# A change to a kernel

A Trainium2 kernel in raw Bass. Each change is traced through the code before it is run; then its result is given, and at the end why.

## The inputs

The reference program's inputs, by name, type and shape:

~~~text
x: float32 [8, 128, 256]
fside_S2_0: float32 [128]
ctx_2048: float32 [8, 128, 256]
L0_attn_Wq: float32 [256, 256]
L0_attn_bq: float32 [256]
L0_attn_Bq: float32 [16, 256]
L0_attn_Aq: float32 [256, 16]
L0_attn_Wk: float32 [256, 256]
L0_attn_bk: float32 [256]
L0_attn_Bk: float32 [16, 256]
L0_attn_Ak: float32 [256, 16]
L0_attn_Wv: float32 [256, 256]
L0_attn_bv: float32 [256]
L0_attn_Bv: float32 [16, 256]
L0_attn_Av: float32 [256, 16]
L0_attn_Wo: float32 [256, 256]
L0_attn_bo: float32 [256]
L0_attn_Bo: float32 [16, 256]
L0_attn_Ao: float32 [256, 16]
L0_xattn_k: float32 [16, 256]
L0_ffn_wg: float32 [256, 8]
L0_ffn_w1: float32 [8, 128, 256]
L0_ffn_w2: float32 [8, 256, 128]
~~~

## The kernel

This version passes the check below. Parts that the changes do not touch are left out, as marked.

~~~python
from contextlib import ExitStack
import concourse.bass as bass
from concourse import mybir
F32 = mybir.dt.float32
F32R = mybir.dt.float32r
I32 = mybir.dt.int32
ALU = mybir.AluOpType
ACT = mybir.ActivationFunctionType
AX = mybir.AxisListType
B = 8
S = 128
# ... lines 12 to 19 stand in the diff
NH = 16
CH = S // NH
E, TOP, HID = 8, 4, 128
EPS = 1e-5
NEWTON = 3
NEWTON_OPS = 1 + 4 * NEWTON
MATS = 4
Q, K, V, O = range(MATS)
# ... lines 28 to 32 left out
HID_BUFS = 4
ROOT_AT = 4, 6, 7
WARM = 13
AHEAD = 2
# ... lines 37 to 43 stand in the diff
            return stack.enter_context(nc.sbuf_tensor(name, shape, dt))
        def sem(name):
            return stack.enter_context(nc.semaphore(name))
        x_sb = sb("x_sb", [S, B, D])
        xT_sb = sb("xT_sb", [128, 2, C, S])
        ctx_r = sb("ctx_r", [S, B, D])
        ctx_c = sb("ctx_c", [128, B, C, S])
        w_sb = sb("w_sb", [128, MATS, C, D])
# ... lines 52 to 54 left out
        bqk_sb = sb("bqk_sb", [128, 2, C])
        bvo_sb = sb("bvo_sb", [128, 2, D])
# ... lines 57 to 59 left out
        ffn_hi = sb("ffn_hi", [128, FFN_W], F32R)
        ffn_lo = sb("ffn_lo", [128, FFN_W], F32R)
        wg_sb = sb("wg_sb", [128, C, E])
# ... lines 63 to 82 stand in the diff
        x2 = x_sb
        stats = sb("stats", [S, HB, 6])
        moments = sb("moments", [S, HB, 2])
# ... lines 86 to 93 left out
        vT = sb("vT", [128, B, C, S])
        skip_ctx = sb("skip_ctx", [S, B, D])
# ... lines 96 to 102 stand in the diff
        above = sb("above", [S, B, E * E])
        ties = sb("ties", [S, B, E * E])
        rank = sb("rank", [S, B, E])
        chosen = sb("chosen", [S, B, E])
        top = sb("top", [S, B])
# ... lines 108 to 119 stand in the diff
        ps_hidden, ps_expert = bank[3:5], [*bank[0:3], bank[5]]
        ps_gates = ps_expert[3], ps_turn[0]
        ld_w, ld_lora, ld_small, ld_const = [sem("ld_wqk"), sem("ld_wvo")], sem("ld_lora"), sem("ld_small"), sem("ld_const")
        ld_x, ld_ctx_rows, ld_ctx_cols = sem("ld_x"), sem("ld_ctx_rows"), sem("ld_ctx_cols")
        ld_wg, ld_ffn = sem("ld_wg"), sem("ld_ffn")
        ld_xT = [sem("ld_xT0"), sem("ld_xT1")]
        ld_toep = [sem(f"ld_toep{i}") for i in range(TOEP_SLOTS)]
        stored = sem("stored")
        lora_done, w_ready, cleared, xb_ready = sem("lora_done"), sem("w_ready"), sem("cleared"), sem("xb_ready")
# ... lines 129 to 138 stand in the diff
        offset_mult, offset_ready, offset_here = sem("offset_mult"), sem("offset_ready"), sem("offset_here")
        rooted = sem("rooted")
        vT_done, vT_ready, gated_ready, blocks_done, direct_ready, base_ready = (
            sem("vT_done"), sem("vT_ready"), sem("gated_ready"), sem("blocks_done"), sem("direct_ready"),
            sem("base_ready"))
        kv_ready, conv_done, z_ready, mixT_ready = sem("kv_ready"), sem("conv_done"), sem("z_ready"), sem("mixT_ready")
        mix_done, x2_summed, x2_ready = sem("mix_done"), sem("x2_summed"), sem("x2_ready")
# ... lines 146 to 148 left out
        w_hi_ready, w_lo_ready, x2T_split, h_split, skip_ready = (
# ... lines 150 to 160 left out
        def _(sp):
# ... lines 162 to 164 left out
            sp.dma_start(xT_sb[:, 0], xT[0]).then_inc(ld_xT[0], 16)
            sp.dma_start(w_sb[:, V:], WT[:, V:]).then_inc(ld_w[1], 16)
            sp.dma_start(xT_sb[:, 1], xT[1]).then_inc(ld_xT[1], 16)
            sp.dma_start(ctx_r[:], ctx_rows.rearrange("b s d -> s b d")).then_inc(ld_ctx_rows, 16)
            sp.dma_start(x_sb[:], x.rearrange("b s d -> s b d")).then_inc(ld_x, 16)
            sp.dma_start(ctx_c[:], ctx_cols).then_inc(ld_ctx_cols, 16)
            for u in range(TOEP_SLOTS):
# ... lines 172 to 182 stand in the diff
                with sp.Fori(TOEP_SLOTS if n == 0 else 0, NH - TOEP_SLOTS + 1, TOEP_SLOTS) as i:
                    for u in range(TOEP_SLOTS):
                        sp.wait_ge(conv_done, NH * n + i + u - TOEP_SLOTS + 1)
                        sp.dma_start(toep_sb[:, u], toep[bass.ds(i + u, 1)].rearrange("o p k m -> (o p) k m")
                                     ).then_inc(ld_toep[u], 16)
            with sp.Fori(0, B) as b:
                sp.wait_ge(final_ready, b + 1)
                sp.dma_start(out[bass.ds(b, 1)].rearrange("o s d -> (o s) d"),
                             final[:, bass.ds(b, 1), :].rearrange("s o d -> s (o d)")).then_inc(stored, 16)
            sp.wait_ge(stored, 16 * B)
        @block.scalar
        def _(act):
            act.dma_start(const_sb[:], consts).then_inc(ld_const, 16)
# ... lines 196 to 259 stand in the diff
            vT_out(B - 1)
            for part in range(W_PARTS // 2 + 1, W_PARTS):
                weights_hi(part, 1)
            def x2_norm(n):
                act.wait_ge(offset_ready if n == 0 else offset_here, 1)
                for q in range(HB):
                    nc.scalar.activation(x2[:, HB * n + q], x2[:, HB * n + q], ACT.Identity, bias=offset[:, q:q + 1],
                                         scale=rstd[:, q:q + 1]).then_inc(x2_ready, 1)
# ... lines 268 to 303 left out
        def _(pool):
            nc.gpsimd.memset(vz[:], 0.0).then_inc(cleared, 1)
# ... lines 306 to 318 stand in the diff
                if 0 in steps:
                    pool.wait_ge(guessed, call + 1)
                    nc.gpsimd.tensor_tensor(hv, v, minus_half[:, 0:n], ALU.mult).then_inc(newton, 1)
                for k in steps:
                    at = done + 1 + 4 * k
                    pool.wait_ge(newton, at)
                    nc.gpsimd.tensor_tensor(a, y, y, ALU.mult).then_inc(newton, 1)
                    pool.wait_ge(newton, at + 1)
                    nc.gpsimd.tensor_tensor(a, a, hv, ALU.mult).then_inc(newton, 1)
                    pool.wait_ge(newton, at + 2)
                    nc.gpsimd.tensor_tensor(a, a, three_halves[:, 0:n], ALU.add).then_inc(newton, 1)
                    pool.wait_ge(newton, at + 3)
                    nc.gpsimd.tensor_tensor(y, y, a, ALU.mult).then_inc(newton, 1)
            def row_offset(call):
                pool.wait_ge(newton, NEWTON_OPS * (call + 1))
                nc.gpsimd.tensor_tensor(offset[:], moments[:, :, 0], rstd[:], ALU.mult).then_inc(offset_mult, 1)
                pool.wait_ge(offset_mult, 1)
# ... lines 336 to 344 stand in the diff
                    pool.wait_ge(conv_done, k - CONV_BUFS + 1)
                shape = [128, HB * C, CH, CH]
                at = lambda t: t[:, half(n), :, bass.ds(CH * h, CH)].rearrange("p b c i -> p (b c) i")
                nc.gpsimd.tensor_tensor(
# ... lines 349 to 407 stand in the diff
            with pool.Fori(8, NH - 3, CONV_BUFS) as i:
                for u in range(CONV_BUFS):
                    products(0, i + u, u)
            base(B - 1, 1)
            pool.wait_ge(vT_ready, B)
            with pool.Fori(0, NH // CONV_BUFS - 1) as i:
# ... lines 414 to 421 left out
            def split_x2T(pair):
                pool.wait_ge(x2T_ready, 4 * (pair // 2) + 3 + pair % 2)
                at = lambda t: t[:, :, 2 * S * pair:2 * S * (pair + 1)]
# ... lines 425 to 450 left out
        def _(dve):
            def row(t, b):
                return t[:, bass.ds(b, 1), :].rearrange("p o d -> p (o d)")
            def statistics(rows, here=False, at=0):
                n = len(rows)
                cols = slice(at, at + n)
                dve.drain()
                for u, r in enumerate(rows):
                    nc.vector.bn_stats(stats[:, at + u], r)
                dve.drain()
                for u in range(n):
                    nc.vector.bn_aggr(moments[:, at + u], stats[:, at + u])
                dve.drain()
                v, y = nw_v[:, cols], rstd[:, cols]
                nc.vector.tensor_scalar(v, moments[:, cols, 1], EPS, None, ALU.add)
                if here:
                    nc.vector.tensor_scalar(nw_h[:, cols], moments[:, cols, 1], EPS, -0.5, ALU.add, ALU.mult)
                dve.drain()
                first_guess = nc.vector.tensor_scalar(y.bitcast(I32), v.bitcast(I32), -0.5, float(0x5F3759DF), ALU.mult,
                                                      ALU.add)
                if not here:
                    first_guess.then_inc(guessed, 1)
# ... lines 473 to 486 left out
            def layernorm(call, rows, outs, ready, at=0):
                if call is not None:
                    dve.wait_ge(newton, NEWTON_OPS * (call + 1))
                for u, (r, o) in enumerate(zip(rows, outs)):
                    nc.vector.tensor_scalar(o, r, moments[:, at + u, 0:1], rstd[:, at + u:at + u + 1], ALU.subtract,
                                            ALU.mult).then_inc(ready, 1)
            nc.vector.memset(warm[:], 0.0).then_inc(warm_ready, 1)
            def add_lora(m):
                dve.wait_ge(ld_w[m // 2], 16)
                dve.wait_ge(lora_done, m + 1)
                nc.vector.scalar_tensor_tensor(
                    out=w_sb[:, m].rearrange("p c d -> p (c d)"), in0=ps_lora[m][:], scalar=LORA,
                    in1=w_sb[:, m].rearrange("p c d -> p (c d)"), op0=ALU.mult, op1=ALU.add).then_inc(w_ready, 1)
            def v_out(b, slot):
                dve.wait_ge(v_done, b + 1)
                for e in range(2):
# ... lines 503 to 526 stand in the diff
            def direct_out(b):
# ... lines 528 to 569 stand in the diff
                    dve.wait_ge(mixT_ready, k - 1)
                nc.vector.tensor_tensor(
                    z[:, par % 2].rearrange("p (m i j) -> p m i j", i=CH, j=CH),
                    ps_conv[par][:].rearrange("p (m i j) -> p m i j", i=CH, j=CH),
                    ctx_c[:, half(n), :, bass.ds(CH * h, CH)].rearrange("p b c i -> p (b c) i").unsqueeze(3)
                    .to_broadcast([128, HB * C, CH, CH]), ALU.mult).then_inc(z_ready, 1)
            def gather(n, h, k, par):
                dve.wait_ge(z_ready, k + 1)
                nc.vector.tensor_reduce(
                    mixT[:, half(n), :, bass.ds(CH * h, CH)].rearrange("p b c i -> p (b c) i"),
                    z[:, par % 2].rearrange("p (m i j) -> p m j i", i=CH, j=CH), AX.X, ALU.add).then_inc(mixT_ready, 1)
            def two_heads(n, h, u):
                k = NH * n + h
                first = isinstance(k, int) and k == 0
                query(n, h, k, u, first)
# ... lines 585 to 599 stand in the diff
            with dve.Fori(2 * CONV_BUFS, NH - 3, CONV_BUFS) as i:
                two_heads(0, i, 0)
                two_heads(0, i + 2, 2)
            def x2_sum(pair):
                dve.wait_ge(mix_done, pair + 1)
                for b in (2 * pair, 2 * pair + 1):
                    dve.wait_ge(base_ready, b + 1)
# ... lines 607 to 718 left out
        def _(pe):
            mm = nc.tensor.matmul
            turn_block = nc.tensor.transpose
            pe.wait_ge(warm_ready, 1)
            for _ in range(WARM):
                mm(bank[0][:, 0:S], warm[:], warm[:], start=True, stop=True)
            pe.wait_ge(ld_lora, 32)
            def lora(m):
                for c in range(C):
# ... lines 728 to 787 stand in the diff
                last.then_inc(vT_done, 1)
            def convolve(k, slot, first=False):
                pe.wait_ge(ld_toep[slot], 4 * (k - slot) + 16)
                pe.wait_ge(kv_ready, k + 1)
                if not first:
                    pe.wait_ge(z_ready, k - CONV_BUFS + 1)
                near, far = toep_sb[:, slot, 0], toep_sb[:, slot, 1]
                chunk = lambda t, c: t.rearrange("p (b c n) -> p b c n", b=HB, c=C)[:, :, c]
                mm(ps_conv[slot][:], near, kv[:, slot], start=True, stop=False)
                mm(chunk(ps_conv[slot][:], 1), far, chunk(kv[:, slot], 0), start=False, stop=True).then_inc(conv_done, 1)
# ... lines 798 to 862 stand in the diff
                    convolve(i + u, u)
            def turn_mix(pair):
                for b in (2 * pair, 2 * pair + 1):
                    for c in range(C):
                        at = (b % 2) * D + c * 128
                        last = turn_block(ps_turn[b // 2 % 2][:, at:at + 128], mixT[:, b, c], ident)
                last.then_inc(mix_done, 1)
            def turn_x2(n):
                for b in range(HB * n, HB * n + HB):
                    pe.wait_ge(x2_ready, b + 1)
                    for c in range(C):
                        at = (b % 2) * D + c * 128
# ... lines 875 to 903 left out
            def hidden(p, e, first=False):
# ... lines 905 to 909 left out
                for c in range(C):
                    at = lambda t: t[:, c, bass.ds(2 * S * p, 2 * S)]
# ... lines 912 to 914 left out
            def expert(p, e, first=False):
# ... lines 916 to 919 left out
                for u in range(2):
                    at = lambda t: t[:, e % HID_BUFS, u * S:(u + 1) * S]
# ... lines 922 to 957 left out
def kernel(**inputs):
# ... lines 959 to 966 left out
    padded = np.zeros((NH, 128 + D), k.dtype)
    padded[:, 128:] = k
    m, l = np.arange(128)[:, None], np.arange(128)[None, :]
    toep = np.stack([padded[:, 128 + 128 * part + l - m] for part in range(2)], axis=2)
    consts = np.zeros((128, CONSTS), np.float32)
# ... lines 972 to 980 stand in the diff
        "x": x,
        "xT": x.reshape(B, S, C, 128).transpose(0, 3, 2, 1),
# ... lines 983 to 1004 left out
~~~

## The check

Each version is built for the chip and then run in the instruction-level simulator with its race detector on. The run must end, and the outputs must be finite and agree with the reference within bounds. A version can fail by a data race, a semaphore race, a deadlock, NaN or inf, wrong values, a read of memory that it has not written, or a refusal by the build. The simulator fills memory that was never written with NaN and refuses most reads of bytes that still belong to an earlier tile.

## Change 1, to the kernel above

~~~diff
--- before.py
+++ after.py
@@ -12,8 +12,9 @@
 D = 256
 C = D // 128
 HEADS, HD = 16, 16
-GROUPS = 4
-GH = HEADS // GROUPS
+GH = 4
+TILES = 2
+CHUNKS = B * C
 RANK = 16
 LORA = 8.0 / RANK
 SCALE = HD ** -0.5
@@ -37,7 +38,7 @@
 FFN_W = C * E * HID + E * D
 W_PARTS = 8
 W_PART = FFN_W // W_PARTS
-IDENT, BLOCK, HMASK, TRI, CONSTS = 0, 128, 256, 264, 328
+IDENT, BLOCK, HMASK, TRI, CONSTS = 0, 128, 256, 260, 324
 def program(nc, x, xT, ctx_rows, ctx_cols, WT, loraB, loraA, bqk, bvo, skip_bias, toep, ffnT, wgT, consts, out):
     with ExitStack() as stack:
         def sb(name, shape, dt=F32):
@@ -63,20 +64,22 @@
         const_sb = sb("const_sb", [128, CONSTS])
         ident = const_sb[:, IDENT:IDENT + 128]
         block_ones = const_sb[:, BLOCK:BLOCK + 128]
-        head_mask = const_sb[:, HMASK:HMASK + 8].rearrange("p (e w) -> p e w", e=2)
+        head_mask = const_sb[:, HMASK:HMASK + GH]
         earlier = const_sb[:, TRI:TRI + E * E]
         warm = sb("warm", [128, S])
         warmed = sb("warmed", [128, 1])
         qT = sb("qT", [128, 2, C, S])
         kT = sb("kT", [128, 2, C, S])
-        kM = sb("kM", [128, 2, C, 2, GH, S])
+        kM = sb("kM", [128, 2, C, GH, S])
         vz = sb("vz", [S, 2, C, 2, GH, 2 * HD])
-        rowmax = sb("rowmax", [S, 2, GH])
-        bound = sb("bound", [S, 2, GH])
-        prob_sum = sb("prob_sum", [S, 2, GH])
-        inv_sum = sb("inv_sum", [S, 2, GH])
-        probs = sb("probs", [S, 2, GH * S])
-        probsT = sb("probsT", [S, 2, GH * S])
+        bq_scaled = sb("bq_scaled", [128, C])
+        bound = sb("bound", [S, C, TILES, GH])
+        prob_sum = sb("prob_sum", [S, 2, C, TILES, GH])
+        inv_sum = sb("inv_sum", [S, HEADS])
+        inv_wide = sb("inv_wide", [S, HEADS, HD])
+        probs = sb("probs", [S, C, TILES, GH * S])
+        probsT = sb("probsT", [S, C, HEADS // C, S])
+        invT = sb("invT", [128, D])
         attnT = sb("attnT", [128, C, S])
         x1 = sb("x1", [S, B, D])
         x1_now = sb("x1_now", [S, 2, D])
@@ -96,7 +99,7 @@
         gated = direct = skip_ctx
         z = sb("z", [128, 2, HB * C * CH * CH])
         mixT = vT
-        x2T = kM[:, 0].rearrange("p c e w s -> p c (e w s)")
+        x2T = kM[:].rearrange("p u c w s -> p u (c w s)")
         x2T_hi = sb("x2T_hi", [128, C, B * S], F32R)
         x2T_lo = sb("x2T_lo", [128, C, B * S], F32R)
         gate = sb("gate", [S, B, E])
@@ -108,12 +111,12 @@
         soft = sb("soft", [S, B, E])
         total = sb("total", [S, B])
         weight = sb("weight", [S, B, E])
-        hT = probs.rearrange("p e (f s) -> p (e f) s", f=2)
+        hT = probs[:, 0].rearrange("p e (f s) -> p (e f) s", f=2)
         hT_hi = sb("hT_hi", [HID, HID_BUFS, 2 * S], F32R)
         hT_lo = sb("hT_lo", [HID, HID_BUFS, 2 * S], F32R)
         final = x1
         bank = [stack.enter_context(nc.psum_tensor(f"bank{i}", [128, 512], F32)) for i in range(8)]
-        ps_scores, ps_turned = bank[0:2], bank[2:4]
+        ps_heads = [bank[0:2], bank[2:4]]
         ps_attn, ps_qk, ps_v, ps_o = bank[4], bank[5], bank[6], bank[7]
         ps_lora = bank[4:8]
         ps_conv, ps_turn = [bank[5], *bank[0:3]], bank[6:8]
@@ -129,10 +132,11 @@
         warm_ready = sem("warm_ready")
         qk_done, v_done, qk_ready, v_ready, kM_ready = (
             sem("qk_done"), sem("v_done"), sem("qk_ready"), sem("v_ready"), sem("kM_ready"))
-        scores_done, max_ready, bound_ready, probs_ready, inv_ready, scaled_ready, turned_done, probsT_ready = (
-            sem("scores_done"), sem("max_ready"), sem("bound_ready"), sem("probs_ready"), sem("inv_ready"),
-            sem("scaled_ready"), sem("turned_done"),
-            sem("probsT_ready"))
+        scores_done, bound_ready, probs_ready, turned_done, bq_ready = (
+            sem("scores_done"), sem("bound_ready"), sem("probs_ready"), sem("turned_done"), sem("bq_ready"))
+        probsT_ready = [sem("probsT0_ready"), sem("probsT1_ready")]
+        inv_ready, inv_spread, inv_turned, invT_ready = (
+            sem("inv_ready"), sem("inv_spread"), sem("inv_turned"), sem("invT_ready"))
         pv_done, attnT_ready, o_done = sem("pv_done"), sem("attnT_ready"), sem("o_done")
         x1_summed, x1_ready = sem("x1_summed"), sem("x1_ready")
         guessed, newton = sem("guessed"), sem("newton")
@@ -172,11 +176,9 @@
                 sp.dma_start(toep_sb[:, u], toep[u]).then_inc(ld_toep[u], 16)
             sp.dma_start(wg_sb[:], wgT).then_inc(ld_wg, 16)
             sp.dma_start(ffn_sb[:], ffnT[:, 0:FFN_W // 2]).then_inc(ld_ffn, 16)
-            with sp.Fori(2, B - 1, 2) as i:
-                for slot in range(2):
-                    sp.wait_ge(v_done, i + slot - 1)
-                    sp.dma_start(xT_sb[:, slot], xT[bass.ds(i + slot, 1)].rearrange("o p c s -> (o p) c s")
-                                 ).then_inc(ld_xT[slot], 16)
+            for b in range(2, B):
+                sp.wait_ge(v_done, b - 1)
+                sp.dma_start(xT_sb[:, b % 2], xT[b]).then_inc(ld_xT[b % 2], 16)
             sp.wait_ge(w_lo_ready, W_PARTS // 2)
             sp.dma_start(ffn_sb[:], ffnT[:, FFN_W // 2:]).then_inc(ld_ffn, 16)
             for n in range(HALVES):
@@ -196,64 +198,66 @@
             act.dma_start(bqk_sb[:], bqk).then_inc(ld_small, 16)
             act.dma_start(bvo_sb[:], bvo.partition_broadcast(128)).then_inc(ld_small, 16)
             act.dma_start(skip_sb[:], skip_bias).then_inc(ld_small, 16)
-            def qk_out(b, slot):
-                act.wait_ge(qk_done, b + 1)
-                for c in range(C):
-                    for m, buf in ((Q, qT), (K, kT)):
-                        nc.scalar.activation(buf[:, slot, c], ps_qk[:, (2 * c + m) * S:(2 * c + m + 1) * S],
-                                             ACT.Identity, bias=bqk_sb[:, m, c:c + 1]).then_inc(qk_ready, 1)
-            def exp(G, par, first=False):
-                act.wait_ge(bound_ready, G + 1)
-                if not first:
-                    act.wait_ge(turned_done, G - 1)
-                for w in range(GH):
-                    ins = nc.scalar.activation(probs[:, par, w * S:(w + 1) * S], ps_scores[par][:, w * S:(w + 1) * S],
-                                               ACT.Exp, bias=bound[:, par, w:w + 1], scale=SCALE,
-                                               accum_out=prob_sum[:, par, w:w + 1])
+            def qk_out(m):
+                b, c = m // C, m % C
+                ps = ps_attn if m == 1 else ps_qk
+                at = c if m > 1 else 0
+                act.wait_ge(qk_done, m + 1)
+                nc.scalar.activation(qT[:, b % 2, c], ps[:, 2 * at * S:(2 * at + 1) * S], ACT.Identity,
+                                     bias=bq_scaled[:, c:c + 1], scale=SCALE).then_inc(qk_ready, 1)
+                nc.scalar.activation(kT[:, b % 2, c], ps[:, (2 * at + 1) * S:(2 * at + 2) * S], ACT.Identity,
+                                     bias=bqk_sb[:, K, c:c + 1]).then_inc(qk_ready, 1)
+            def exp(n, t):
+                b, c = n // C, n % C
+                act.wait_ge(bound_ready, 2 * n + t + 1)
+                for r in range(GH):
+                    ins = nc.scalar.activation(probs[:, c, t, r * S:(r + 1) * S], ps_heads[c][t][:, r * S:(r + 1) * S],
+                                               ACT.Exp, bias=bound[:, c, t, r:r + 1],
+                                               accum_out=prob_sum[:, b % 2, c, t, r:r + 1])
                 ins.then_inc(probs_ready, 1)
-            def turned_out(G, par, first=False):
-                act.wait_ge(turned_done, G + 1)
-                if not first:
-                    act.wait_ge(pv_done, G - 1)
-                nc.scalar.copy(probsT[:, par], ps_turned[par][:]).then_inc(probsT_ready, 1)
+            def turned_out(n):
+                c = n % C
+                act.wait_ge(turned_done, 2 * n + 1)
+                if n >= C:
+                    act.wait_ge(pv_done, n - C + 1)
+                nc.scalar.copy(probsT[:, c, 0:GH].rearrange("p r s -> p (r s)"), ps_heads[c][0][:]
+                               ).then_inc(probsT_ready[0], 1)
+            def inv_out(b):
+                act.wait_ge(inv_turned, b + 1)
+                nc.scalar.copy(invT[:], ps_attn[:, D:2 * D]).then_inc(invT_ready, 1)
             def vT_out(b):
                 act.wait_ge(vT_done, b + 1)
-                nc.scalar.copy(vT[:, bass.ds(b, 1)].rearrange("p o c s -> p (o c s)"), ps_v[:, D:2 * D]
-                               ).then_inc(vT_ready, 1)
+                nc.scalar.copy(vT[:, b].rearrange("p c s -> p (c s)"), ps_v[:, D:2 * D]).then_inc(vT_ready, 1)
             def weights_hi(part, second):
                 nc.scalar.copy(ffn_hi[:, bass.ds(W_PART * part, W_PART)],
                                ffn_sb[:, bass.ds(W_PART * (part - W_PARTS // 2 * second), W_PART)]).then_inc(w_hi_ready, 1)
-            def step(b, slot, before=2, last=False, part=None):
-                for g in range(GROUPS):
-                    G = GROUPS * b + g
-                    if not last or g < GROUPS - 1:
-                        exp(G + 1, (g + 1) % 2, before == 0 and g == 0)
-                    if g == 0 and not last:
-                        if before:
-                            act.wait_ge(scores_done, GROUPS * b)
-                            act.wait_ge(kM_ready, 4 * b)
-                        qk_out(b + 1, 1 - slot)
-                    if g == GROUPS - 1 and before == 2:
-                        vT_out(b - 2)
-                    turned_out(G, g % 2, before == 0 and g < 2)
-                    if g == 2 and part is not None:
-                        weights_hi(part, 0)
             act.wait_ge(warm_ready, 1)
             nc.scalar.activation(warmed[:], warm[:, 0:1], ACT.Exp)
             act.wait_ge(ld_small, 48)
-            qk_out(0, 0)
+            act.wait_ge(bq_ready, 1)
+            qk_out(0)
+            qk_out(1)
             act.wait_ge(ld_ctx_rows, 16)
             nc.scalar.activation(skip_ctx[:].rearrange("p b d -> p (b d)"), ctx_r[:].rearrange("p b d -> p (b d)"),
                                  ACT.Copy, scale=skip_sb[:, 0:1]).then_inc(skip_ready, 1)
-            exp(0, 0, True)
-            step(0, 0, before=0)
-            step(1, 1, before=1)
-            act.wait_ge(ld_ffn, 16)
-            with act.Fori(2, B - 3, 2) as i:
-                step(i, 0, part=i - 2)
-                step(i + 1, 1, part=i - 1)
-            step(B - 2, 0)
-            step(B - 1, 1, last=True)
+            for n in range(CHUNKS):
+                b, c = n // C, n % C
+                exp(n, 0)
+                if n + 2 < CHUNKS:
+                    qk_out(n + 2)
+                if c == 0 and b >= 4:
+                    vT_out(b - 4)
+                exp(n, 1)
+                turned_out(n)
+                if c == 0 and b >= 1:
+                    inv_out(b - 1)
+                if c == 1 and 2 <= b < 2 + W_PARTS // 2:
+                    if b == 2:
+                        act.wait_ge(ld_ffn, 16)
+                    weights_hi(b - 2, 0)
+            inv_out(B - 1)
+            vT_out(B - 4)
+            vT_out(B - 3)
             vT_out(B - 2)
             act.wait_ge(ld_ffn, 32)
             weights_hi(W_PARTS // 2, 1)
@@ -306,13 +310,14 @@
             nc.gpsimd.memset(minus_half[:], -0.5).then_inc(cleared, 1)
             nc.gpsimd.memset(three_halves[:], 1.5).then_inc(cleared, 1)
             nc.gpsimd.memset(minus_one[:], -1.0).then_inc(cleared, 1)
-            def mask_keys(b, slot):
-                for c in range(C):
-                    pool.wait_ge(qk_ready, 4 * b + 2 * c + 2)
-                    for e in range(2):
-                        nc.gpsimd.tensor_tensor(
-                            kM[:, slot, c, e], kT[:, slot, c].unsqueeze(1).to_broadcast([128, GH, S]),
-                            head_mask[:, e].unsqueeze(2).to_broadcast([128, GH, S]), ALU.mult).then_inc(kM_ready, 1)
+            def mask_keys(m):
+                b, c = m // C, m % C
+                pool.wait_ge(qk_ready, 2 * m + 2)
+                if m >= 2 * C:
+                    pool.wait_ge(scores_done, 2 * (m - 2 * C) + 2)
+                nc.gpsimd.tensor_tensor(
+                    kM[:, b % 2, c], kT[:, b % 2, c].unsqueeze(1).to_broadcast([128, GH, S]),
+                    head_mask.unsqueeze(2).to_broadcast([128, GH, S]), ALU.mult).then_inc(kM_ready, 1)
             def inverse_root(call, n, steps=range(NEWTON)):
                 done = NEWTON_OPS * call
                 v, hv, a, y = nw_v[:, 0:n], nw_h[:, 0:n], nw_a[:, 0:n], rstd[:, 0:n]
@@ -336,9 +341,7 @@
                 nc.gpsimd.tensor_tensor(offset[:], offset[:], minus_one[:], ALU.mult).then_inc(offset_ready, 1)
             def base(b, slot):
                 pool.wait_ge(direct_ready, b + 1)
-                row = x1[:, bass.ds(b, 1), :].rearrange("p o d -> p (o d)")
-                nc.gpsimd.tensor_tensor(row, x1_now[:, slot], direct[:, bass.ds(b, 1), :].rearrange("p o d -> p (o d)"),
-                                        ALU.add).then_inc(base_ready, 1)
+                nc.gpsimd.tensor_tensor(x1[:, b], x1_now[:, slot], direct[:, b], ALU.add).then_inc(base_ready, 1)
             def products(n, h, slot, first=False):
                 k = NH * n + h
                 if not first:
@@ -349,59 +352,54 @@
                     kv[:, slot].rearrange("p (m i j) -> p m i j", i=CH, j=CH), at(vT).unsqueeze(3).to_broadcast(shape),
                     at(ctx_c).unsqueeze(2).to_broadcast(shape), ALU.mult).then_inc(kv_ready, 1)
             pool.wait_ge(ld_const, 16)
-            mask_keys(0, 0)
-            mask_keys(1, 1)
+            mask_keys(0)
+            mask_keys(1)
             def with_bias(b):
-                one = x_sb[:, bass.ds(b, 1), :].rearrange("p o d -> p (o d)")
-                nc.gpsimd.tensor_tensor(one, one, bvo_sb[:, 1], ALU.add).then_inc(xb_ready, 1)
+                nc.gpsimd.tensor_tensor(x_sb[:, b], x_sb[:, b], bvo_sb[:, 1], ALU.add).then_inc(xb_ready, 1)
             def gate_direct(b, slot):
                 pool.wait_ge(x1_ready, b + 1)
-                nc.gpsimd.tensor_tensor(gated[:, bass.ds(b, 1), :].rearrange("p o d -> p (o d)"), x1_now[:, slot],
-                                        skip_ctx[:, bass.ds(b, 1), :].rearrange("p o d -> p (o d)"), ALU.mult
-                                        ).then_inc(gated_ready, 1)
+                nc.gpsimd.tensor_tensor(gated[:, b], x1_now[:, slot], skip_ctx[:, b], ALU.mult).then_inc(gated_ready, 1)
             def weights_lo(part, second):
                 pool.wait_ge(w_hi_ready, part + 1)
                 cut = bass.ds(W_PART * part, W_PART)
                 whole = ffn_sb[:, bass.ds(W_PART * (part - W_PARTS // 2 * second), W_PART)]
                 nc.gpsimd.tensor_tensor(ffn_lo[:, cut], whole, ffn_hi[:, cut].bitcast(F32), ALU.subtract
                                         ).then_inc(w_lo_ready, 1)
-            pool.wait_ge(ld_x, 16)
-            pool.wait_ge(ld_small, 48)
-            with_bias(0)
             pool.wait_ge(cleared, CLEARED)
-            def step(b, slot, before=2, last=False, part=None, root=True):
-                if not last:
-                    pool.wait_ge(scores_done, GROUPS * b)
-                    mask_keys(b + 1, 1 - slot)
-                if before == 2:
-                    gate_direct(b - 2, slot)
-                with_bias(b)
-                if part is not None:
-                    weights_lo(part, 0)
-                if before == 2:
-                    base(b - 2, slot)
-                if root:
-                    inverse_root(b - 1, 1)
-            step(1, 1, before=1)
-            pool.wait_ge(skip_ready, 1)
-            with pool.Fori(2, B - 3, 2) as i:
-                step(i, 0, part=i - 2)
-                step(i + 1, 1, part=i - 1)
-            step(B - 2, 0, root=False)
+            for n in range(CHUNKS):
+                b, c = n // C, n % C
+                if n + 2 < CHUNKS:
+                    mask_keys(n + 2)
+                if n == 0:
+                    pool.wait_ge(ld_x, 16)
+                    pool.wait_ge(ld_small, 48)
+                if c == 0:
+                    with_bias(b)
+                    if b == 3:
+                        pool.wait_ge(skip_ready, 1)
+                    if b >= 3:
+                        gate_direct(b - 3, (b - 3) % 2)
+                    if 3 <= b < 3 + W_PARTS // 2:
+                        weights_lo(b - 3, 0)
+                elif b >= 2:
+                    inverse_root(b - 2, 1)
+                    if b >= 4:
+                        base(b - 4, b % 2)
             pool.wait_ge(ld_ctx_cols, 16)
             pool.wait_ge(vT_ready, HB)
             products(0, 0, 0, True)
             products(0, 1, 1, True)
-            inverse_root(B - 3, 1)
+            gate_direct(B - 3, 1)
             products(0, 2, 2, True)
+            inverse_root(B - 2, 1)
             products(0, 3, 3, True)
-            step(B - 1, 1, last=True)
+            base(B - 4, 0)
             products(0, 4, 0)
             gate_direct(B - 2, 0)
             products(0, 5, 1)
-            inverse_root(B - 1, 1, (0,))
+            base(B - 3, 1)
+            inverse_root(B - 1, 1)
             products(0, 6, 2)
-            inverse_root(B - 1, 1, range(1, NEWTON))
             products(0, 7, 3)
             base(B - 2, 0)
             gate_direct(B - 1, 1)
@@ -503,24 +501,39 @@
                     cut = lambda t: t.rearrange("p (c w e d) -> p c w e d", c=C, w=GH, e=2)[:, :, :, e, :]
                     nc.vector.tensor_tensor(vz[:, slot, :, e, :, HD * e:HD * (e + 1)], cut(ps_v[:, 0:D]),
                                             cut(bvo_sb[:, 0]), ALU.add).then_inc(v_ready, 1)
-            def row_bound(G, par, first=False):
-                dve.wait_ge(scores_done, G + 1)
-                nc.vector.tensor_reduce(rowmax[:, par], ps_scores[par][:].rearrange("p (h k) -> p h k", h=GH), AX.X,
-                                        ALU.max).then_inc(max_ready, 1)
-                if not first:
-                    dve.wait_ge(probs_ready, G - 1)
-                dve.wait_ge(max_ready, G + 1)
-                nc.vector.tensor_scalar(bound[:, par], rowmax[:, par], -SCALE, None, ALU.mult).then_inc(bound_ready, 1)
-            def scale(G, par):
-                dve.wait_ge(probs_ready, G + 1)
-                nc.vector.reciprocal(inv_sum[:, par], prob_sum[:, par]).then_inc(inv_ready, 1)
-                dve.wait_ge(inv_ready, G + 1)
-                heads = probs[:, par].rearrange("p (h k) -> p h k", h=GH)
-                nc.vector.tensor_tensor(heads, heads, inv_sum[:, par].unsqueeze(2).to_broadcast([S, GH, S]), ALU.mult
-                                        ).then_inc(scaled_ready, 1)
+            def row_bound(n, t):
+                c = n % C
+                dve.wait_ge(scores_done, 2 * n + t + 1)
+                if n >= C:
+                    dve.wait_ge(probs_ready, 2 * (n - C) + t + 1)
+                nc.vector.tensor_reduce(bound[:, c, t], ps_heads[c][t][:].rearrange("p (h k) -> p h k", h=GH), AX.X,
+                                        ALU.max, negate=True).then_inc(bound_ready, 1)
+            def inverse(b):
+                dve.wait_ge(probs_ready, 2 * C * (b + 1))
+                if b > 0:
+                    dve.wait_ge(inv_spread, b)
+                nc.vector.reciprocal(inv_sum[:], prob_sum[:, b % 2].rearrange("p c t r -> p (c t r)")
+                                     ).then_inc(inv_ready, 1)
+            def spread(b):
+                dve.wait_ge(inv_ready, b + 1)
+                if b > 0:
+                    dve.wait_ge(inv_turned, b)
+                nc.vector.tensor_copy(inv_wide[:], inv_sum[:].unsqueeze(2).to_broadcast([S, HEADS, HD])
+                                      ).then_inc(inv_spread, 1)
+            def turned_out(n):
+                c = n % C
+                dve.wait_ge(turned_done, 2 * n + 2)
+                if n >= C:
+                    dve.wait_ge(pv_done, n - C + 1)
+                nc.vector.tensor_copy(probsT[:, c, GH:2 * GH].rearrange("p r s -> p (r s)"), ps_heads[c][1][:]
+                                      ).then_inc(probsT_ready[1], 1)
             def attn_out(b):
-                dve.wait_ge(pv_done, GROUPS * b + GROUPS)
-                nc.vector.tensor_copy(attnT[:].rearrange("p c s -> p (c s)"), ps_attn[:, 0:D]).then_inc(attnT_ready, 1)
+                dve.wait_ge(pv_done, C * b + C)
+                dve.wait_ge(invT_ready, b + 1)
+                if b > 0:
+                    dve.wait_ge(o_done, b)
+                nc.vector.tensor_tensor(attnT[:].rearrange("p c s -> p (c s)"), ps_attn[:, 0:D], invT[:], ALU.mult
+                                        ).then_inc(attnT_ready, 1)
             def residual(b):
                 dve.wait_ge(o_done, b + 1)
                 nc.vector.tensor_tensor(row(x1, b), ps_o[:, 0:D], row(x_sb, b), ALU.add).then_inc(x1_summed, 1)
@@ -528,42 +541,44 @@
                 dve.wait_ge(blocks_done, b + 1)
                 nc.vector.tensor_tensor(row(direct, b), ps_o[:, D:2 * D], row(ctx_r, b), ALU.mult
                                         ).then_inc(direct_ready, 1)
-            def step(b, slot, before=2, last=False):
-                for g in range(GROUPS):
-                    G = GROUPS * b + g
-                    scale(G, g % 2)
-                    if g < 2 or not last:
-                        row_bound(G + 2, g % 2)
-                    if g == 0 and before:
-                        attn_out(b - 1)
-                    if g == 1 and not last:
-                        v_out(b + 1, 1 - slot)
-                    if g == 2 and before:
-                        dve.wait_ge(xb_ready, b)
-                        residual(b - 1)
-                    if g == 2 and before == 2:
-                        layernorm(b - 2, [row(x1, b - 2)], [x1_now[:, slot]], x1_ready)
-                    if g == 3 and before == 2:
-                        direct_out(b - 2)
-                    if g == 3 and before:
-                        statistics([row(x1, b - 1)])
+            dve.wait_ge(ld_small, 48)
+            nc.vector.tensor_scalar(bq_scaled[:], bqk_sb[:, Q], SCALE, None, ALU.mult).then_inc(bq_ready, 1)
             for m in (Q, K, V):
                 add_lora(m)
-            row_bound(0, 0, True)
-            row_bound(1, 1, True)
+            for n in range(C):
+                for t in range(TILES):
+                    row_bound(n, t)
             add_lora(O)
-            dve.wait_ge(ld_small, 48)
             dve.wait_ge(cleared, CLEARED)
             v_out(0, 0)
-            step(0, 0, before=0)
-            step(1, 1, before=1)
-            dve.wait_ge(ld_ctx_rows, 16)
+            for n in range(CHUNKS):
+                b, c = n // C, n % C
+                if n > 0:
+                    turned_out(n - 1)
+                if 0 < n < CHUNKS - 1:
+                    for t in range(TILES):
+                        row_bound(n + 1, t)
+                if c == 0:
+                    if b >= 3:
+                        layernorm(b - 3, [x1[:, b - 3]], [x1_now[:, (b - 3) % 2]], x1_ready)
+                    if b >= 2:
+                        dve.wait_ge(xb_ready, b - 1)
+                        residual(b - 2)
+                    if b >= 1:
+                        attn_out(b - 1)
+                    if b >= 2:
+                        statistics([x1[:, b - 2]])
+                else:
+                    if b + 1 < B:
+                        v_out(b + 1, (b + 1) % 2)
+                    inverse(b)
+                    if b == 4:
+                        dve.wait_ge(ld_ctx_rows, 16)
+                    if b >= 4:
+                        direct_out(b - 4)
+                    spread(b)
+            turned_out(CHUNKS - 1)
             dve.wait_ge(ld_ctx_cols, 16)
-            with dve.Fori(2, B - 3, 2) as i:
-                step(i, 0)
-                step(i + 1, 1)
-            step(B - 2, 0)
-            step(B - 1, 1, last=True)
             def query(n, h, k, par, first=False):
                 dve.wait_ge(conv_done, k + 1)
                 if not first:
@@ -585,15 +600,20 @@
                 query(n, h + 1, k + 1, u + 1, first)
                 gather(n, h, k, u)
                 gather(n, h + 1, k + 1, u + 1)
+            layernorm(B - 3, [x1[:, B - 3]], [x1_now[:, 1]], x1_ready)
+            dve.wait_ge(xb_ready, B)
+            residual(B - 2)
             attn_out(B - 1)
+            statistics([x1[:, B - 2]])
             two_heads(0, 0, 0)
+            direct_out(B - 4)
             layernorm(B - 2, [x1[:, B - 2]], [x1_now[:, 0]], x1_ready)
-            dve.wait_ge(xb_ready, B)
             residual(B - 1)
             statistics([x1[:, B - 1]])
             two_heads(0, 2, 2)
+            direct_out(B - 3)
+            two_heads(0, 4, 0)
             direct_out(B - 2)
-            two_heads(0, 4, 0)
             layernorm(B - 1, [x1[:, B - 1]], [x1_now[:, 1]], x1_ready)
             two_heads(0, 6, 2)
             direct_out(B - 1)
@@ -728,60 +748,79 @@
                     last = mm(ps_lora[m][:, c * D:(c + 1) * D], loraB_sb[:, m, c * 128:(c + 1) * 128], loraA_sb[:, m],
                               start=True, stop=True)
                 last.then_inc(lora_done, 1)
-            def project_qk(b, slot, first=False):
-                pe.wait_ge(ld_xT[slot], 8 * (b - slot) + 16)
-                if not first:
-                    pe.wait_ge(qk_ready, 4 * b)
+            def project_qk(m):
+                b, c = m // C, m % C
+                ps = ps_attn if m == 1 else ps_qk
+                at = c if m > 1 else 0
+                pe.wait_ge(ld_xT[b % 2], 16 * (b // 2) + 16)
+                if m >= 2:
+                    pe.wait_ge(qk_ready, 2 * m - 2)
+                if m >= 2 * C:
+                    pe.wait_ge(kM_ready, m - 2 * C + 1)
+                for mat in (Q, K):
+                    for d in range(C):
+                        last = mm(ps[:, (2 * at + mat) * S:(2 * at + mat + 1) * S], w_sb[:, mat, d, c * 128:(c + 1) * 128],
+                                  xT_sb[:, b % 2, d], start=(d == 0), stop=(d == C - 1))
+                last.then_inc(qk_done, 1)
+            def project_v(b):
+                if b > 0:
+                    pe.wait_ge(v_ready, 2 * b)
+                if b >= 5:
+                    pe.wait_ge(vT_ready, b - 4)
+                for d in range(C):
+                    last = mm(ps_v[:, 0:D], xT_sb[:, b % 2, d], w_sb[:, V, d], start=(d == 0), stop=(d == C - 1))
+                last.then_inc(v_done, 1)
+            def scores(n):
+                b, c = n // C, n % C
+                pe.wait_ge(qk_ready, 2 * n + 1)
+                pe.wait_ge(kM_ready, n + 1)
+                if n >= C:
+                    pe.wait_ge(probsT_ready[0], n - C + 1)
+                    pe.wait_ge(probsT_ready[1], n - C + 1)
+                for t in range(TILES):
+                    rows = slice(64 * t, 64 * t + 64)
+                    mm(ps_heads[c][t][:], qT[rows, b % 2, c], kM[rows, b % 2, c].rearrange("p w s -> p (w s)"), start=True,
+                       stop=True).then_inc(scores_done, 1)
+            def turn(n, t):
+                c = n % C
+                pe.wait_ge(probs_ready, 2 * n + t + 1)
+                for r in range(GH):
+                    last = turn_block(ps_heads[c][t][:, r * S:(r + 1) * S], probs[:, c, t, r * S:(r + 1) * S], ident)
+                last.then_inc(turned_done, 1)
+            def weigh(n):
+                b, c = n // C, n % C
+                pe.wait_ge(probsT_ready[0], n + 1)
+                pe.wait_ge(probsT_ready[1], n + 1)
+                if c == 0:
+                    pe.wait_ge(v_ready, 2 * b + 2)
+                    if b > 0:
+                        pe.wait_ge(attnT_ready, b)
+                for e in range(2):
+                    for w in range(GH):
+                        last = mm(ps_attn[32 * w:32 * w + 32, c * S:(c + 1) * S], vz[:, b % 2, c, e, w],
+                                  probsT[:, c, 2 * w + e], start=(c == 0 and e == 0), stop=(e == 1),
+                                  skip_group_check=True)
+                last.then_inc(pv_done, 1)
+            def turn_inverse(b):
+                pe.wait_ge(inv_spread, b + 1)
                 for c in range(C):
-                    for m in (Q, K):
-                        at = 2 * c + m
-                        for d in range(C):
-                            last = mm(ps_qk[:, at * S:(at + 1) * S], w_sb[:, m, d, c * 128:(c + 1) * 128],
-                                      xT_sb[:, slot, d], start=(d == 0), stop=(d == C - 1))
-                last.then_inc(qk_done, 1)
-            def project_v(b, slot, first=False):
-                if not first:
-                    pe.wait_ge(v_ready, 2 * b)
-                for d in range(C):
-                    last = mm(ps_v[:, 0:D], xT_sb[:, slot, d], w_sb[:, V, d], start=(d == 0), stop=(d == C - 1))
-                last.then_inc(v_done, 1)
-            def scores(b, g, slot, first=False):
-                c, e = g // 2, g % 2
-                if e == 0:
-                    pe.wait_ge(qk_ready, 4 * b + 2 * c + 1)
-                pe.wait_ge(kM_ready, 4 * b + 2 * c + e + 1)
-                if not first:
-                    pe.wait_ge(probs_ready, GROUPS * b + g - 1)
-                mm(ps_scores[e][:], qT[:, slot, c], kM[:, slot, c, e].rearrange("p w s -> p (w s)"), start=True,
-                   stop=True).then_inc(scores_done, 1)
-            def turn(G, par, first=False):
-                pe.wait_ge(scaled_ready, G + 1)
-                if not first:
-                    pe.wait_ge(probsT_ready, G - 1)
-                for n in range(GH):
-                    last = turn_block(ps_turned[par][:, n * S:(n + 1) * S], probs[:, par, n * S:(n + 1) * S], ident)
-                last.then_inc(turned_done, 1)
-            def weigh(b, g, slot, first=False):
-                c, e = g // 2, g % 2
-                G = GROUPS * b + g
-                pe.wait_ge(probsT_ready, G + 1)
-                if g == 0:
-                    pe.wait_ge(v_ready, 2 * b + 2)
-                    if not first:
-                        pe.wait_ge(attnT_ready, b)
-                for w in range(GH):
-                    last = mm(ps_attn[32 * w:32 * w + 32, c * S:(c + 1) * S], vz[:, slot, c, e, w],
-                              probsT[:, e, w * S:(w + 1) * S], start=(g == 0), stop=(g == GROUPS - 1),
-                              skip_group_check=True)
-                last.then_inc(pv_done, 1)
+                    heads = inv_wide[:, c * (HEADS // C):(c + 1) * (HEADS // C)].rearrange("p h d -> p (h d)")
+                    last = turn_block(ps_attn[:, D + c * S:D + (c + 1) * S], heads, ident)
+                last.then_inc(inv_turned, 1)
             def project_o(b):
                 pe.wait_ge(attnT_ready, b + 1)
+                if b > 0:
+                    pe.wait_ge(x1_summed, b)
+                if b >= 4:
+                    pe.wait_ge(direct_ready, b - 3)
                 for c in range(C):
                     last = mm(ps_o[:, 0:D], attnT[:, c], w_sb[:, O, c], start=(c == 0), stop=(c == C - 1))
                 last.then_inc(o_done, 1)
             def turn_x1(b, slot, v_before):
                 pe.wait_ge(v_ready, 2 * v_before)
                 pe.wait_ge(x1_ready, b + 1)
+                if b > 0:
+                    pe.wait_ge(vT_ready, b)
                 for c in range(C):
                     last = turn_block(ps_v[:, D + c * 128:D + (c + 1) * 128],
                                       x1_now[:, slot, c * 128:(c + 1) * 128], ident)
@@ -798,65 +837,63 @@
             def sum_channels(b, x1_before):
                 pe.wait_ge(gated_ready, b + 1)
                 pe.wait_ge(x1_summed, x1_before)
-                mm(ps_o[:, D:2 * D], block_ones, gated[:, bass.ds(b, 1), :].rearrange("p o d -> p (o d)"),
-                   start=True, stop=True).then_inc(blocks_done, 1)
-            def step(b, slot, before=2, last=False):
-                for g in range(GROUPS):
-                    if g < 2:
-                        scores(b, g + 2, slot)
-                    elif not last:
-                        scores(b + 1, g - 2, 1 - slot)
-                    if g == 0 and before and not last:
-                        project_qk(b + 1, 1 - slot)
-                    if g == 1 and not last:
-                        project_v(b + 1, 1 - slot)
-                    elif g == 1:
-                        convolve(0, 0, True)
-                    if g == 2 and before:
-                        project_o(b - 1)
-                    if g == GROUPS - 1 and before == 2:
-                        turn_x1(b - 2, slot, B if last else b + 2)
-                        sum_channels(b - 2, b)
-                    turn(GROUPS * b + g, g % 2, before == 0 and g < 2)
-                    if g > 0:
-                        weigh(b, g - 1, slot, before == 0)
-                    elif before:
-                        weigh(b - 1, GROUPS - 1, 1 - slot)
-                if before == 2:
-                    pe.wait_ge(vT_ready, b - 1)
+                if b > 0:
+                    pe.wait_ge(direct_ready, b)
+                mm(ps_o[:, D:2 * D], block_ones, gated[:, b], start=True, stop=True).then_inc(blocks_done, 1)
             for m in (Q, K, V):
                 lora(m)
             pe.wait_ge(w_ready, K + 1)
-            project_qk(0, 0, True)
+            project_qk(0)
+            project_qk(1)
             pe.wait_ge(w_ready, V + 1)
-            project_v(0, 0, True)
+            project_v(0)
             lora(O)
             pe.wait_ge(ld_const, 16)
             pe.wait_ge(cleared, CLEARED)
-            scores(0, 0, 0, True)
-            scores(0, 1, 0, True)
-            project_qk(1, 1)
-            step(0, 0, before=0)
-            step(1, 1, before=1)
-            with pe.Fori(2, B - 3, 2) as i:
-                step(i, 0)
-                step(i + 1, 1)
-            step(B - 2, 0)
-            step(B - 1, 1, last=True)
-            weigh(B - 1, GROUPS - 1, 1)
+            scores(0)
+            scores(1)
+            project_qk(2)
+            for n in range(CHUNKS):
+                b, c = n // C, n % C
+                turn(n, 0)
+                if 0 < n < CHUNKS - 1:
+                    scores(n + 1)
+                if n > 0:
+                    weigh(n - 1)
+                if c == 0 and b > 0:
+                    turn_inverse(b - 1)
+                turn(n, 1)
+                if n + 3 < CHUNKS:
+                    project_qk(n + 3)
+                if c == 0:
+                    if b + 1 < B:
+                        project_v(b + 1)
+                    if b >= 4:
+                        sum_channels(b - 4, b - 1)
+                else:
+                    if b >= 1:
+                        if b == 1:
+                            pe.wait_ge(w_ready, O + 1)
+                        project_o(b - 1)
+                    if b >= 3:
+                        turn_x1(b - 3, (b - 3) % 2, min(b + 2, B))
+            weigh(CHUNKS - 1)
+            turn_inverse(B - 1)
+            convolve(0, 0, True)
             convolve(1, 1, True)
+            sum_channels(B - 4, B - 1)
+            turn_x1(B - 3, 1, B)
             project_o(B - 1)
             convolve(2, 2, True)
+            convolve(3, 3, True)
+            sum_channels(B - 3, B)
             turn_x1(B - 2, 0, B)
-            convolve(3, 3, True)
-            sum_channels(B - 2, B)
             convolve(4, 0)
             convolve(5, 1)
+            sum_channels(B - 2, B)
             convolve(6, 2)
-            pe.wait_ge(vT_ready, B - 1)
             turn_x1(B - 1, 1, B)
             convolve(7, 3)
-            pe.wait_ge(direct_ready, B - 1)
             sum_channels(B - 1, B)
             with pe.Fori(2 * CONV_BUFS, NH - 3, CONV_BUFS) as i:
                 for u in range(CONV_BUFS):
@@ -972,9 +1009,8 @@
     p = np.arange(128)
     consts[p, IDENT + p] = 1
     consts[:, BLOCK:BLOCK + 128] = p[:, None] // CH == p[None, :] // CH
-    for e in range(2):
-        for w in range(GH):
-            consts[:, HMASK + GH * e + w] = p // HD == 2 * w + e
+    for w in range(GH):
+        consts[:, HMASK + w] = p // HD % GH == w
     ex = np.arange(E)
     consts[:, TRI:TRI + E * E] = (ex[None, :] < ex[:, None]).reshape(-1)[None, :]
     arrays = {
~~~

### Trace

1. Hunks in order.
- Constants: `GH = 4`, `TILES`, `CHUNKS = 16`; `HMASK` shrinks to 4 columns, `CONSTS` = 260 + 64 = 324.
- SBUF: `kM`, `probs`, `probsT`, `bound`, `prob_sum` reshaped; `inv_wide`, `invT`, `bq_scaled` are new; `x2T`, `hT` re-viewed.
- PSUM: `ps_heads` over banks 0-3; `ps_attn` (bank 4) also takes transposed inverses in columns D:2D.
- Semaphores: `bq_ready`, two `probsT_ready`, `inv_spread`, `inv_turned`, `invT_ready` added; `max_ready`, `scaled_ready` removed.
- SP: `xT` loads unrolled.
- ACT: `qk_out` per chunk, `exp`, `turned_out`, `inv_out`, `vT_out` delayed.
- Pool: `mask_keys` per chunk; `gate_direct`, `inverse_root`, `base` re-staggered.
- DVE: `row_bound` with negate, `inverse`, `spread`, half of the probsT copies; `layernorm`, `residual`, `direct_out` re-staggered.
- PE: 64-row score tiles, `turn_inverse`, new loop and tail.
- Host: mask `p // HD % GH == w`.

2. Do the shapes hold? `kM[:]` gives [128, 2, 2*4*128 = 1024] for `x2T`, which equals C by B*S. `probs[:, 0]` is [128, 2, 512] and becomes four slots of 256 for `hT`, matching HID_BUFS = 4. The mask selects head 4t + w on rows 64t to 64t+63. `probsT` index 4t + r meets `2 * w + e` in `weigh`, and `prob_sum` flattens to head c*8 + 4t + r. All agree.

3. Are the score tiles legal? `qT[rows, ...]` and `kM[rows, ...]` both start at partition 0 or 64 with K = 64. The outputs fill banks `ps_heads[c][0]` and `[c][1]`. The Trainium skill's PSUM page forbids different row tiles in one bank at once; here the banks differ.

4. Do the written-bits of bank 4 survive? `weigh(2b)` starts with `start=(c == 0 and e == 0)` in each quadrant, clearing the whole bank there. Columns S:2S then have clear bits until `weigh(2b+1)`, whose e = 0 overwrites and whose e = 1 adds. `turn_inverse(b-1)` is issued after `weigh(2b-1)` and before `weigh(2b)`, so it falls in neither gap. `weigh(2b)` waits `attnT_ready` b, which follows `invT_ready` b, so the ACT and DVE reads of bank 4 are over.

5. Can `project_qk(m)` write bank 5 while ACT reads its other half? In PE trip n, m = n+3 follows `turn(n, 1)`, which waits `probs_ready` 2n+2. That is `exp(n, 1)`, after `qk_out(n+2)` on the in-order ACT queue. For m = 2, `qk_out(1)` reads bank 4 and `qk_ready` 2 covers `qk_out(0)`. Clean.

6. Are the reused attention buffers safe? `exp(n, t)` overwrites `probs[:, c, t]` after bound, scores(n) and both `probsT_ready` n-1, hence after `turn(n-2)`. `prob_sum[:, b % 2]` was read by `inverse(b-2)` in DVE trip 2b-3, before `row_bound(2b)` in trip 2b-1. `kM` is guarded by `scores_done, 2 * (m - 2 * C) + 2`, and `kT` by `kM_ready` in `project_qk`. For `xT_sb`, b = 2 waits `v_done` 1, and `project_v(0)` comes after `project_qk(1)`; for b = 7, `project_v(5)` follows `project_qk(11)` in trip 8. These close.

7. Does any cycle of waits stand? At trip 10, DVE needs scores(11); PE needs `kM_ready` 12 from pool trip 9, which needs `qk_out(11)` in ACT trip 9, whose `project_qk(11)` is in PE trip 8. `attn_out(4)` needs `invT_ready` 5 from ACT trip 10, fed by `turn_inverse(4)` in PE trip 10 and by `spread(4)` in DVE trip 9. `layernorm(2)` needs newton 39 from pool trip 9, after `statistics(2)` in DVE trip 8. Every dependency points backwards, so no deadlock is seen.

8. Who guards `x1_now`? It has two slots. `layernorm(b-3)` writes slot (b-3)%2 in DVE trip 2b. The previous occupant, row b-5, is read by `gate_direct`, `turn_x1` and `base(b-5)`. Take b = 5: `layernorm(2)` writes slot 0. Its wait is `newton, NEWTON_OPS * (call + 1)` = 39. Pool trip 9 runs `inverse_root(b - 2, 1)`, here call 2, and only afterwards `base(b - 4, b % 2)`, which is `base(0, 0)` reading `x1_now[:, 0]`. So newton reaches 39 before `base(0)` need have begun.

9. Could another DVE wait cover that read? `row_bound(11)` reaches Pool through `kM_ready` 12, the `mask_keys(11)` that opens pool trip 9, before `inverse_root`. `xb_ready` is waited after `layernorm`, and its value 4 belongs to `with_bias(3)`. `gated_ready` for `sum_channels` comes from pool trip 8 or earlier. `base_ready` is first waited in `x2_sum`. `pool.wait_ge(direct_ready, b + 1)` orders base after `direct_out(0)` in DVE trip 9, but not before trip 10's write. The read on GpSimd and the write on VectorE are unordered. The removed code called `base(b - 2, slot)` before `inverse_root(b - 1, 1)`; the new order drops that protection.

10. The tail repeats it. Pool runs `inverse_root(B - 2, 1)`, `products(0, 3, 3, True)`, then `base(B - 4, 0)`, reading slot 0. DVE runs `direct_out(B - 4)` and next `layernorm(B - 2, ..., [x1_now[:, 0]])`. The base needs that `direct_ready` 5 while `layernorm` waits only for newton 91, already possible. By contrast `base(B - 3, 1)` precedes `inverse_root(B - 1, 1)`, so the `layernorm(B - 1)` write is ordered.

11. Is bank 7 kept apart? `sum_channels(0, 3)` is PE trip 8; `direct_out(0)` reads `ps_o[:, D:2 * D]` in DVE trip 9. PE trip 9 issues `project_o(3)` into `ps_o[:, 0:D]`, waiting `attnT_ready` 4 and `x1_summed` 3, both from DVE trip 8; `if b >= 4` skips `direct_ready`. At trip 11, `project_o(4)` waits `direct_ready` 1, while `direct_out(1)` belongs to DVE trip 11. The wait is one short each time. The PSUM page says that a TensorE write and a VectorE read of one bank and quadrant collide even at disjoint columns. Both sides follow `exp(9, 1)`, so overlap is plausible.

12. Weighing: numbers, shapes and progress appear sound. Two missing orders remain, the `x1_now` slot reuse between `base` and `layernorm`, and the bank 7 overlap of `project_o` with `direct_out`. Bank 7 at trip 9 may be met first, then `x1_now` from trip 10 on; both are the same kind of fault. The forecast is that the race detector reports a data race before any output comparison.

Verdict before the run: it fails with a data race (chance of passing: 6 in 100).

### Result

The version failed with a data race.

~~~text
PsumBankConflict: PSUM bank conflict (core 0): DVE READ(bank7) and the earlier PE WRITE(bank7) both use PSUM bank 7, partitions 0-31, and nothing orders them: the earlier instruction is PE instruction #278 and engine DVE is only synchronized with PE instructions through #260.
Prior Instruction I-2965 :  PE Matmult out=[dt.float32@bank7_set:[[512, 128], [1, 256]]] in=[dt.float32@w_sb_set+1792:[[2048, 128], [1, 256]], dt.float32@attnT_set+128:[[256, 128], [1, 128]]] start_tensor_calc=False stop_tensor_calc=True tile_size=(128, 128) tile_position=(0, 0)  update:S[o_done]++1
Current Instruction I-1613 : DVE TensorTensor wait:S[blocks_done]>=1 out=[dt.float32@skip_ctx_set:[[2048, 128], [1, 256]]] in=[dt.float32@bank7_set+256:[[512, 128], [1, 256]], dt.float32@ctx_r_set:[[2048, 128], [1, 256]]] op=AluOpType.mult  update:S[direct_ready]++1
~~~

## Trying a fix

Step 11 found this fault: PE #278 is `project_o(3)`, whose write of bank 7 meets the `blocks_done` >= 1 read of `direct_out(0)`; DVE is synchronized only through #260. Every wait must rise by one. The `base` orders of steps 8 to 10 are mended too.

~~~diff
--- before.py
+++ after.py
@@ -383,7 +383,7 @@
                         weights_lo(b - 3, 0)
                 elif b >= 2:
-                    inverse_root(b - 2, 1)
                     if b >= 4:
                         base(b - 4, b % 2)
+                    inverse_root(b - 2, 1)
             pool.wait_ge(ld_ctx_cols, 16)
             pool.wait_ge(vT_ready, HB)
@@ -392,7 +392,7 @@
             gate_direct(B - 3, 1)
             products(0, 2, 2, True)
+            base(B - 4, 0)
             inverse_root(B - 2, 1)
             products(0, 3, 3, True)
-            base(B - 4, 0)
             products(0, 4, 0)
             gate_direct(B - 2, 0)
@@ -812,6 +812,6 @@
                 if b > 0:
                     pe.wait_ge(x1_summed, b)
-                if b >= 4:
-                    pe.wait_ge(direct_ready, b - 3)
+                if b >= 3:
+                    pe.wait_ge(direct_ready, b - 2)
                 for c in range(C):
                     last = mm(ps_o[:, 0:D], attnT[:, c], w_sb[:, O, c], start=(c == 0), stop=(c == C - 1))
~~~

`project_o(b)` now waits for `direct_out(b - 3)`, the last reader of bank 7 issued for an earlier `sum_channels`. Each `base` precedes the root whose `newton` count admits the next write of its `x1_now` slot. The new waits could deadlock, but `direct_out(4)` needs only products 0 and 1, both before `base(B - 4, 0)`, and `sum_channels(B - 4, B - 1)` precedes `project_o(B - 1)`. A fault in left-out lines remains the larger risk. Chance of passing: 83 in 100.

The patched version passed the check.

The pass confirms that the wait of `project_o` and the earlier `base` calls together satisfy the check, and that the new waits bring no deadlock; it was not run on a chip. No run reported the `x1_now` race or tested a hunk alone. The patch cures both. It gives up overlap: `inverse_root` now queues behind `base` and its `direct_ready` wait. A `base_ready` wait before `layernorm` would also order the slot.

## Why change 1 failed

The deciding rule is on the PSUM page of the Trainium skill: two engines in one bank and quadrant at once collide even at disjoint columns. In the old kernel `project_o(b)` waited `attnT_ready` b + 1, from an `attn_out` issued after `direct_out(b - 2)` on DVE. The change issues `attn_out(b)` before `direct_out(b - 3)`, so that wait no longer covers the last read of the other half.

For `x1_now`, the slot's last read must be ordered before its next write; a `base` queued behind the increment that `layernorm` waits for is not covered by that wait.

On a chip, an overlap in bank 7 gets error 1004 and mostly wrong read data (not run).

The trace in hindsight. The forecast was right. Step 11 decided it, and gave the actual pair with the guard that skips the wait. The result confirms that nothing orders step 11's pair; it does not show that the two overlap in time. It also bears out step 12's guess that bank 7 would be met first.

The second fault, of steps 8 to 10, was not reported by any run. The code supports it: newton 39 and 91 could be reached before `base(0, 0)` and `base(B - 4, 0)`. The patched version lacks it, since both calls now precede the `inverse_root` whose count releases the write.

Step 7's claim of no deadlock was not tested to the end by the failing run; the patched version, which has more waits, ran to its end.

To carry over. When a software pipeline is re-staggered, recount for each PSUM bank that two engines use, disjoint columns included, which trip holds each PE write and each DVE or ACT access, and check that the wait's guard and count cover the very first and every later row. Do the same for slots whose last reader moved behind the increment that releases the next writer.
